# A change to a kernel

A Trainium2 kernel in raw Bass. Each change is traced through the code before it is run; then its result is given, and at the end why.

## The inputs

The reference program's inputs, by name, type and shape:

~~~text
x: float32 [3125, 128]
src: int32 [103125]
dst: int32 [103125]
edge_type_32: int32 [103125]
edge_weight1: float32 [103125, 1]
L0_gnn_W: float32 [128, 128]
L0_gnn_att_src: float32 [8, 16]
L0_gnn_att_dst: float32 [8, 16]
L0_gnn_bias: float32 [128]
L1_gnn_weight: float32 [8, 128, 128]
L1_gnn_w_comp: float32 [32, 8]
L1_gnn_loop_weight: float32 [128, 128]
L1_gnn_h_bias: float32 [128]
~~~

## The kernel

This version passes the check below. Parts that the changes do not touch are left out, as marked.

~~~python
from contextlib import ExitStack
import concourse.bass as bass
from concourse import mybir
P = 128
N, E, D, H, C, R, B = 3125, 103125, 128, 8, 16, 32, 8
TILE = 128
G = 8
SL = 4
NG = -(-(E - TILE * G) // (TILE * G * SL)) * SL + 1
T = NG * G
TT = T + SL * G
NI = (NG - 1) // SL
W0, S0 = 32, 4
W1, S1 = 16, 2
NB = -(-N // P)
NP = NB * P
CB = 5
NC = NB // CB
CW = CB * P
ROW0 = D + H
HW = D + 2 * H
SPREAD = 60.0
EPS = 1e-5
SLOPE = 0.2
VS = 14
M2 = 32 + H
def build(nc, x, src_t, dst_t, typ_t, wgt_t, w_att, att_src, att_dst, bias0, basis,
          w_comp, w_loop, bias1, out):
    f32, i32 = mybir.dt.float32, mybir.dt.int32
    ALU, ACT, AX = mybir.AluOpType, mybir.ActivationFunctionType, mybir.AxisListType
    ctx = ExitStack()
    with ctx:
        def sb(name, shape, dt=f32):
            return ctx.enter_context(nc.sbuf_tensor(name, shape, dt))
        def sem(name):
            return ctx.enter_context(nc.semaphore(name))
        table0 = nc.dram_tensor("table0", (NP, ROW0), f32, kind="Internal").ap()
        table1 = nc.dram_tensor("table1", (NP, D), f32, kind="Internal").ap()
        coef_row = nc.dram_tensor("coef_row", (TILE, B), f32, kind="Internal").ap()
# ... lines 40 to 57 left out
        ident = sb("ident", [P, P])
        iota_i = sb("iota_i", [P, W0], i32)
        iota = sb("iota", [P, W0])
        quad = sb("quad", [P, 4])
        head_of = sb("head_of", [P, H])
        head_to = sb("head_to", [H, P])
        pick = sb("pick", [M2, 2 * H])
        w_sb = sb("w_sb", [P, D])
        wT = sb("wT", [P, D])
# ... lines 67 to 74 left out
        bias0_b = sb("bias0_b", [P, D])
        bias1_b = sb("bias1_b", [P, D])
        eps_t = sb("eps_t", [P, 1])
        smax = sb("smax", [M2, 1])
        smin = sb("smin", [M2, 1])
        bad = sb("bad", [P, 4])
        mark = sb("mark", [P, 6])
        flag_f = sb("flag_f", [1, 1])
        flag = sb("flag", [1, 1], i32)
        stats = sb("stats", [P, CB, 6])
        mv = sb("mv", [P, CB, 2])
        nmr = sb("nmr", [P, CB])
        smc = sb("smc", [M2, 2, NC])
        rinv = sb("rinv", [P, CB])
        rstd = sb("rstd", [P, CB])
        work = sb("work", [P, SL * G * ROW0 + 3 * G * D])
        GW = SL * G * ROW0
        g0 = work[:, 0:GW].rearrange("p (s t f) -> p s t f", s=SL, t=G)
        msg = work[:, GW:GW + G * D].rearrange("p (t f) -> p t f", t=G)
        g1 = work[:, 0:SL * G * D].rearrange("p (s t f) -> p s t f", s=SL, t=G)
        sel1 = work[:, GW:GW + 2 * G * D].rearrange("p (s t b w) -> p s t b w", s=2, t=G, b=B)
        hc = work[:, 0:2 * CW].rearrange("p (s f) -> p s f", s=2)
        hcT = work[:, 2 * CW:3 * CW]
        tmp3 = work[:, 3 * CW:4 * CW].rearrange("p (b f) -> p b f", b=CB)
        stg = work[:, 4 * CW:5 * CW]
        dstg = work[0:H, 5 * CW:6 * CW]
        basei = big[:, 5 * NP:5 * NP + TT].bitcast(i32)
        dst_i = big[:, 5 * NP + TT:5 * NP + 2 * TT].bitcast(i32)
        typ_i = big[:, 5 * NP + 2 * TT:5 * NP + 3 * TT].bitcast(i32)
        chk = big[:, 6 * NP + NB * HW:6 * NP + NB * HW + TT]
        dst_f = hl[:, TT:2 * TT]
        base_f, clip0, clip1, real = (h1T[:, k * TT:k * TT + TT] if k < 3 else hl[:, 0:TT] for k in range(4))
        gz, gm, gp = (work[0:H, k * TILE:k * TILE + TILE] for k in range(3))
        hwT = work[:, GW + 3 * G * D - NP:GW + 3 * G * D]
        gcb = msg.rearrange("p t f -> p (t f)")
        aggc = work[:, 0:2 * B * P].rearrange("p (s b n) -> p s b n", s=2, b=B)
        pre = work[:, 2 * B * P:2 * B * P + 2 * P].rearrange("p (s n) -> p s n", s=2)
        outc = work[:, 2 * B * P + 2 * P:2 * B * P + 4 * P].rearrange("p (s n) -> p s n", s=2)
        first = sb("first", [1, TT], i32)
        idx = sb("idx", [P, SL, G], i32)
        oh = sb("oh", [P, 2, G, W0])
        ohT = sb("ohT", [P, 2, P])
        awin = sb("awin", [M2, 2, 4, W0])
        bdw = sb("bdw", [P, 2, 4, 2 * H])
        zt = sb("zt", [P, G, H])
        lt = sb("lt", [P, G, H])
        pt = sb("pt", [P, 2, G, H])
        oh1 = sb("oh1", [P, G, W1])
        coef = sb("coef", [P, G, B])
        pself = sb("pself", [P, NB, H])
        zself = sb("zself", [P, NB, H])
        lself = sb("lself", [P, NB, H])
        den_s = sb("den_s", [P, CB, H])
        rden = sb("rden", [P, CB, H])
        ps = ctx.enter_context(nc.psum_tensor("ps", [P, 8 * 512], f32))
        def at(start, size):
            return slice(start, start + size) if isinstance(start, int) else bass.ds(start, size)
        def bank(k, cols, off=0):
            return ps[:, k * 512 + off:k * 512 + off + cols]
        s_const = sem("s_const")
        s_edges = sem("s_edges")
# ... lines 136 to 153 left out
        s_prep = sem("s_prep")
        got0 = [sem(f"got0_{s}") for s in range(SL)]
        got1 = [sem(f"got1_{s}") for s in range(SL)]
        s_idx = sem("s_idx")
        s_oh = sem("s_oh")
        s_ohp = sem("s_ohp")
        s_ohT = sem("s_ohT")
        s_awin = sem("s_awin")
        s_winp = sem("s_winp")
        s_bdw = sem("s_bdw")
        s_ade = sem("s_ade")
        s_log = sem("s_log")
        s_p = sem("s_p")
        s_msg = sem("s_msg")
# ... lines 168 to 196 left out
        s_zero = sem("s_zero")
        s_fst = sem("s_fst")
        s_fp = sem("s_fp")
        s_fv = sem("s_fv")
        s_fo = sem("s_fo")
        s_out = [sem("s_out_a"), sem("s_out_b")]
        s_gv = sem("s_gv")
        s_gst = sem("s_gst")
        s_gt = sem("s_gt")
        s_ghw = sem("s_ghw")
        s_gz = sem("s_gz")
        s_gp = sem("s_gp")
        s_gb = sem("s_gb")
        s_gc = sem("s_gc")
        s_gw = sem("s_gw")
        s_gr = sem("s_gr")
        s_gu = sem("s_gu")
        block = ctx.enter_context(nc.Block())
        def pairs(eng, step):
            with eng.Fori(0, NC // 2) as i:
                step(i * 2, 0)
                step(i * 2 + 1, 1)
            step(NC - 1, 0)
        def last_chunk(c):
            return isinstance(c, int) and c == NC - 1
        def groups(eng, step):
            step(0, 0, 1)
            with eng.Fori(0, NI) as i:
                for k in range(1, SL + 1):
                    step(i * SL + k, k % SL, i + 1 + k // SL)
        CONST_DMAS = 11
        EDGE_DMAS = 5
        @block.sync
        def _(sp):
            sp.dma_start(xs[:, :].rearrange("p (b f) -> p b f", b=NB),
                         x.rearrange("(b p) f -> p b f", p=P)).then_inc(s_x, 16)
            sp.dma_start(w_sb[:], w_att).then_inc(s_const, 16)
# ... lines 234 to 247 left out
            with sp.Fori(0, NC) as c:
                sp.wait_ge(s_prjc, c + 1)
                sp.dma_start(table0[bass.ds(c * CW, CW), :].rearrange("(b p) f -> p b f", p=P),
                             hw[:, bass.ds(c * CB, CB), 0:ROW0]).then_inc(s_tab0, 16)
            sp.sem_inc(s_hfree, 2)
            def store_h1(c, s):
                sp.wait_ge(s_hc, c + NC + 1)
                sp.dma_start(table1[at(c * CW, CW), :].rearrange("(b p) f -> p b f", p=P),
                             hc[:, s].rearrange("p (b f) -> p b f", b=CB)).then_inc(s_tab1, 16)
                sp.wait_ge(s_tab1, c * 16 + 16)
                sp.sem_inc(s_hfree, 1)
            pairs(sp, store_h1)
            sp.wait_ge(s_flag, 1)
            general = sp.value_load(flag[0:1, 0:1], min_val=0, max_val=1)
            with sp.If(general > 0):
                with sp.Fori(0, T) as t:
                    sp.wait_ge(s_gc, t + 1)
                    sp.dma_start(coef_row, coef[:, 0, :]).then_inc(s_gw, 16)
                    sp.wait_ge(s_gw, t * 16 + 16)
                    sp.dma_start(msg.rearrange("p t f -> p (t f)"),
                                 coef_row.rearrange("(o e) b -> o (e b)", o=1)[0].partition_broadcast(P)
                                 ).then_inc(s_gr, 16)
            def store(n, s):
                sp.wait_ge(s_fo, n + 3)
                sp.dma_start(out[at(n * P, P), :],
                             outc[:, s, :]).then_inc(s_out[s], 16)
            with sp.Fori(0, NB // 2) as i:
                store(i * 2, 0)
                store(i * 2 + 1, 1)
            store(NB - 1, 0)
            sp.wait_ge(s_out[0], 16 * (NB // 2 + 1))
            sp.wait_ge(s_out[1], 16 * (NB // 2))
        @block.gpsimd
        def _(pool):
            nc.gpsimd.iota(iota_i[:], pattern=[[1, W0]], base=0, channel_multiplier=0).then_inc(s_gset, 1)
            nc.gpsimd.memset(ones[:], 1.0).then_inc(s_gset, 1)
            pool.wait_ge(s_gset, 2)
            nc.gpsimd.affine_select(out=ident[:], in_=ones[:], pattern=[[-1, P]], base=0, channel_multiplier=1,
# ... lines 286 to 290 left out
            nc.gpsimd.affine_select(out=head_to[:], in_=ones[0:H, :], pattern=[[1, P]], base=0,
                                    channel_multiplier=-C, compare_op=ALU.is_ge, fill=0.0).then_inc(s_gset, 1)
            nc.gpsimd.affine_select(out=pick[:, 0:H], in_=ones[0:M2, 0:H], pattern=[[-1, H]], base=0,
                                    channel_multiplier=1, compare_op=ALU.is_equal, fill=0.0).then_inc(s_gset, 1)
            nc.gpsimd.affine_select(out=pick[:, H:2 * H], in_=ones[0:M2, 0:H], pattern=[[-1, H]], base=-32,
                                    channel_multiplier=1, compare_op=ALU.is_equal, fill=0.0).then_inc(s_gset, 1)
            pool.wait_ge(s_gset, 8)
# ... lines 298 to 316 left out
            step = 5
            for loc, width, clipped in ((loc0, W0, clip0), (loc1, W1, clip1)):
                pool.wait_ge(s_gt0, step)
                nc.gpsimd.tensor_scalar(out=clipped, in0=loc[:], scalar1=0.0, scalar2=width - 1.0, op0=ALU.max,
# ... lines 321 to 334 left out
            def gathers(table, g, got, staged):
                def step(gi, s, nth):
                    pool.wait_ge(staged, gi + 1)
                    pool.nop(nofuse=True)
                    for t in range(G):
                        nc.gpsimd.indirect_dma_start(
                            out=g[:, s, t, :], out_offset=None, in_=table,
                            in_offset=bass.IndirectOffsetOnAxis(ap=idx[:, s, t:t + 1], axis=0),
                        ).then_inc(got[s], 16)
                groups(pool, step)
            pool.wait_ge(s_tab0, 16 * NC)
            with pool.If(general < 1):
                gathers(table0, g0, got0, s_idx)
            pool.wait_ge(s_tab1, 16 * NC)
            with pool.If(general < 1):
                gathers(table1, g1, got1, s_idx1)
        @block.scalar
        def _(act):
            def root(chunk):
                act.wait_ge(s_var, chunk + 1)
                nc.scalar.activation(rstd[:], mv[:, :, 1], ACT.Sqrt, bias=eps_t[:], scale=1.0).then_inc(s_sqrt, 1)
            def normalise(chunk, c, s):
                act.wait_ge(s_nmr, chunk + 1)
                for k in range(CB):
                    last = nc.scalar.activation(hc[:, s, k * D:k * D + D], xs[:, at(c * CW + k * D, D)], ACT.Relu,
                                                bias=nmr[:, k:k + 1], scale=rinv[:, k:k + 1])
                last.then_inc(s_hc, 1)
            def prepare(c, s):
                normalise(c, c, s)
                act.wait_ge(s_hcp, c + 1)
                nc.scalar.copy(hcT, bank(0, CW)).then_inc(s_hcT, 1)
                if not last_chunk(c):
                    root(c + 1)
                act.wait_ge(s_prj, c + 1)
                nc.scalar.copy(hw[:, at(c * CB, CB), :],
                               ps[:, 1024:1024 + CB * 256].rearrange("p (b f) -> p b f", b=CB)[:, :, 0:HW]
                               ).then_inc(s_prjc, 1)
# ... lines 372 to 378 left out
            def stage(gi, s, staged):
                nc.scalar.copy(idx[:, s, :], src_i[:, at(gi * G, G)]).then_inc(staged, 1)
            with act.If(general < 1):
                for k in range(SL):
                    stage(k, k, s_idx)
            with act.If(general > 0):
                with act.Fori(0, NC) as c:
                    nc.scalar.copy(stg.rearrange("p (b f) -> p b f", b=CB),
                                   hw[:, bass.ds(c * CB, CB), 0:D]).then_inc(s_gst, 1)
                    act.wait_ge(s_gt, c + 1)
                    nc.scalar.copy(hwT[:, bass.ds(c * CW, CW)], bank(0, CW)).then_inc(s_ghw, 1)
            act.wait_ge(s_slog, 1)
            nc.scalar.activation(pself[:], zself[:], ACT.Exp).then_inc(s_sp, 1)
            def windows(gi):
                for k in range(2):
                    n0 = act.value_load(first[0:1, at(gi * G + k * S0, 1)], min_val=0, max_val=N)
                    last = nc.scalar.copy(awin[:, k, :, :],
                                          winT[0:M2, bass.ds(n0, W0)].unsqueeze(1).to_broadcast([M2, 4, W0]))
                last.then_inc(s_awin, 1)
            def transposed(gi, ready, done):
                act.wait_ge(ready, gi + 1)
                nc.scalar.copy(ohT[:].rearrange("p s e -> p (s e)"), bank(0, 2 * P)).then_inc(done, 1)
            def attention(gi, s, nth):
                act.wait_ge(s_log, gi + 1)
                nc.scalar.activation(pt[:, s % 2], zt[:], ACT.Exp).then_inc(s_p, 1)
                windows(gi + 1)
                transposed(gi + 1, s_ohp, s_ohT)
                act.wait_ge(s_msg, gi + 1)
                stage(gi + SL, s, s_idx)
            with act.If(general < 1):
                act.wait_ge(s_prep, 1)
                windows(0)
                transposed(0, s_ohp, s_ohT)
                groups(act, attention)
            with act.If(general > 0):
                with act.Fori(0, T) as t:
                    act.wait_ge(s_gz, t + 1)
                    nc.scalar.activation(gp, gz, ACT.Exp).then_inc(s_gp, 1)
            act.wait_ge(s_l0, 1)
            def stage_sums(c):
                nc.scalar.copy(stg, aggT[:, at(c * CW, CW)]).then_inc(s_mst, 1)
                nc.scalar.copy(dstg, denT[0:H, at(c * CW, CW)]).then_inc(s_mst, 1)
            def second(c, s):
                root(c + NC)
                if not last_chunk(c):
                    act.wait_ge(s_mtp, c + 1)
                    stage_sums(c + 1)
                act.wait_ge(s_hfree, c + 1)
                normalise(c + NC, c, s)
                act.wait_ge(s_h1p, c + 1)
                nc.scalar.copy(hcT, bank(0, CW)).then_inc(s_h1T, 1)
                nc.scalar.copy(h1T[:, at(c * CW, CW)], bank(0, CW)).then_inc(s_h1T, 1)
                act.wait_ge(s_hlp, c + 1)
                nc.scalar.copy(hl[:, at(c * CW, CW)], bank(6, CW)).then_inc(s_hl, 1)
            stage_sums(0)
            pairs(act, second)
            def relational(gi, s, nth):
                transposed(gi + 1, s_oep, s_oeT)
                act.wait_ge(s_agg1, gi + 1)
                stage(gi + SL, s, s_idx1)
            with act.If(general < 1):
                for k in range(SL):
                    stage(k, k, s_idx1)
                transposed(0, s_oep, s_oeT)
                groups(act, relational)
            act.wait_ge(s_l1, 1)
            def stage_block(n, s):
                act.wait_ge(s_fp, n + 1)
                nc.scalar.copy(aggc[:, s], agg1[:, :, at(n * P, P)]).then_inc(s_fst, 1)
# ... lines 448 to 452 left out
        def _(dve):
            def statistics(chunk, c):
                for k in range(CB):
                    last = nc.vector.bn_stats(out=stats[:, k, :], in_=xs[:, at(c * CW + k * D, D)])
                last.then_inc(s_vs, 1)
                dve.wait_ge(s_vs, chunk * 2 + 1)
                dve.nop(nofuse=True)
                for k in range(CB):
                    last = nc.vector.bn_aggr(out=mv[:, k, :], in_=stats[:, k, :])
                last.then_inc(s_var, 1)
            def scales(chunk):
                dve.wait_ge(s_sqrt, chunk + 1)
                if not isinstance(chunk, int) or chunk:
                    dve.wait_ge(s_hc, chunk)
                nc.vector.reciprocal(rinv[:], rstd[:]).then_inc(s_vs, 1)
                dve.wait_ge(s_vs, chunk * 2 + 2)
                nc.vector.scalar_tensor_tensor(out=nmr[:], in0=mv[:, :, 0], scalar=-1.0, in1=rinv[:], op0=ALU.mult,
                                               op1=ALU.mult).then_inc(s_nmr, 1)
# ... lines 471 to 480 left out
            for k in range(2):
                nc.vector.tensor_tensor(out=att_m[:, k * H:k * H + H], in0=head_of[:],
                                        in1=att_c[:, k:k + 1].to_broadcast([P, H]), op=ALU.mult).then_inc(s_vset, 1)
            nc.vector.tensor_tensor(out=comp_bd[:], in0=quad[:].unsqueeze(2).to_broadcast([P, 4, B]),
                                    in1=comp4[:].unsqueeze(1).to_broadcast([P, 4, B]), op=ALU.mult).then_inc(s_vset, 1)
            nc.vector.tensor_copy(wcat[:, 0:D], w_sb[:]).then_inc(s_vset, 1)
            dve.wait_ge(s_pset, 1)
            nc.vector.tensor_copy(wT[:], bank(0, P)).then_inc(s_vset, 1)
            dve.wait_ge(s_pset, 2)
            nc.vector.tensor_copy(wcat[:, D:HW], bank(1, 2 * H)).then_inc(s_vset, 1)
            for k in (0, 32):
                nc.vector.tensor_copy(w_sc[:, k:k + H], bank(1, H, H)).then_inc(s_vset, 1)
                nc.vector.tensor_copy(w_sc[:, 64 + k:64 + k + H], bank(1, H)).then_inc(s_vset, 1)
            def prepare(c, s):
                if not last_chunk(c):
                    statistics(c + 1, c + 1)
                    scales(c + 1)
                dve.wait_ge(s_sc, c + 1)
                scores = bank(5, CW)
                nc.vector.tensor_reduce(out=smc[:, 0, at(c, 1)], in_=scores[64:64 + M2], axis=AX.X, op=ALU.max)
                nc.vector.tensor_reduce(out=smc[:, 1, at(c, 1)], in_=scores[64:64 + M2], axis=AX.X, op=ALU.min)
                nc.vector.tensor_copy(dscT[0:M2, at(c * CW, CW)], scores[0:M2])
                nc.vector.tensor_copy(sscT[0:M2, at(c * CW, CW)], scores[64:64 + M2]).then_inc(s_scc, 1)
# ... lines 504 to 512 left out
            dve.wait_ge(s_pset, 3)
            nc.vector.tensor_reduce(out=flag_f[:], in_=bank(7, 2)[0:1], axis=AX.X, op=ALU.add).then_inc(s_vset, 1)
            dve.wait_ge(s_vset, VS + 5)
            nc.vector.tensor_scalar(out=flag[:], in0=flag_f[:], scalar1=0.0, scalar2=None,
# ... lines 517 to 522 left out
            with dve.If(general > 0):
# ... lines 524 to 526 left out
                with dve.Fori(0, T) as t:
                    with dve.Fori(0, TILE) as e:
                        u = dve.value_load(src_t[bass.ds(e, 1), bass.ds(t, 1)], min_val=0, max_val=N - 1)
                        v = dve.value_load(dst_t[bass.ds(e, 1), bass.ds(t, 1)], min_val=0, max_val=N)
# ... lines 531 to 542 left out
            dve.wait_ge(s_self, 1)
            nc.vector.tensor_tensor(out=zself[:], in0=hw[:, :, D:ROW0], in1=hw[:, :, ROW0:HW],
                                    op=ALU.add).then_inc(s_sv, 1)
            dve.wait_ge(s_sv, 1)
            nc.vector.scalar_tensor_tensor(out=lself[:], in0=zself[:], scalar=SLOPE, in1=zself[:], op0=ALU.mult,
                                           op1=ALU.max).then_inc(s_sv, 1)
            dve.wait_ge(s_sv, 2)
            nc.vector.tensor_tensor(out=zself[:], in0=lself[:], in1=bank(7, NB * H).rearrange("p (b h) -> p b h", b=NB),
                                    op=ALU.subtract).then_inc(s_slog, 1)
            with dve.If(general > 0):
                dve.wait_ge(s_ghw, NC)
            dve.wait_ge(s_tab0, 16 * NC)
            dve.wait_ge(s_sp, 1)
            nc.vector.tensor_tensor(out=hw[:, :, 0:D].rearrange("p b (h c) -> p b h c", h=H),
                                    in0=hw[:, :, 0:D].rearrange("p b (h c) -> p b h c", h=H),
                                    in1=pself[:].unsqueeze(3).to_broadcast([P, NB, H, C]),
                                    op=ALU.mult).then_inc(s_sv, 1)
            xs3 = xs[:, :].rearrange("p (b f) -> p b f", b=NB)
            nc.vector.tensor_tensor(out=xs3, in0=xs3, in1=bias0_b[:].unsqueeze(1).to_broadcast([P, NB, D]),
                                    op=ALU.add).then_inc(s_sv, 1)
            def one_hot0(gi, s):
                nc.vector.tensor_tensor(
                    out=oh[:, s], in0=loc0[:, at(gi * G, G)].unsqueeze(2).to_broadcast([P, G, W0]),
                    in1=iota[:].unsqueeze(1).to_broadcast([P, G, W0]), op=ALU.is_equal).then_inc(s_oh, 1)
            def spread0(gi):
                dve.wait_ge(s_winp, gi + 1)
                nc.vector.tensor_tensor(
                    out=bdw[:], in0=bank(1, 4 * H).rearrange("p (k h) -> p k h", k=2).unsqueeze(2)
                    .to_broadcast([P, 2, 4, 2 * H]),
                    in1=quad[:].unsqueeze(1).unsqueeze(3).to_broadcast([P, 2, 4, 2 * H]),
                    op=ALU.mult).then_inc(s_bdw, 1)
            def add0(gi, s):
                n0 = [dve.value_load(first[0:1, at(gi * G + k * S0, 1)], min_val=0, max_val=N) for k in range(2)]
                dve.wait_ge(s_agg, gi + 1)
                for k in range(2):
                    dve.wait_ge(s_a0, gi * 4 + 2 * k + 1)
                    for table, part in ((aggT[:, bass.ds(n0[k], W0)], bank(3 + s, W0, k * W0)),
                                        (denT[0:H, bass.ds(n0[k], W0)], bank(5 + s, W0, k * W0)[0:H])):
                        nc.vector.tensor_tensor(out=table, in0=table, in1=part, op=ALU.add).then_inc(s_a0, 1)
            def attention(gi, s, nth):
                ade = bank(2, 2 * 4 * 2 * H).rearrange("p (t h) -> p t h", t=G)
                dve.wait_ge(got0[s], nth * (16 * G))
                dve.wait_ge(s_ade, gi + 1)
                nc.vector.tensor_tensor(out=zt[:], in0=g0[:, s, :, D:ROW0], in1=ade[:, :, 0:H],
                                        op=ALU.add).then_inc(s_v0, 1)
                dve.wait_ge(s_v0, gi * 3 + 1)
                nc.vector.scalar_tensor_tensor(out=lt[:], in0=zt[:], scalar=SLOPE, in1=zt[:], op0=ALU.mult,
                                               op1=ALU.max).then_inc(s_v0, 1)
                dve.wait_ge(s_v0, gi * 3 + 2)
                nc.vector.tensor_tensor(out=lt[:], in0=lt[:], in1=ade[:, :, H:2 * H],
                                        op=ALU.subtract).then_inc(s_v0, 1)
                dve.wait_ge(s_v0, gi * 3 + 3)
                nc.vector.tensor_scalar(out=zt[:], in0=lt[:], scalar1=0.0, scalar2=None,
                                        op0=ALU.min).then_inc(s_log, 1)
                one_hot0(gi + 1, 1 - s % 2)
                dve.wait_ge(s_p, gi + 1)
                nc.vector.tensor_tensor(
                    out=msg.rearrange("p t (h c) -> p t h c", h=H),
                    in0=g0[:, s, :, 0:D].rearrange("p t (h c) -> p t h c", h=H),
                    in1=pt[:, s % 2].unsqueeze(3).to_broadcast([P, G, H, C]), op=ALU.mult).then_inc(s_msg, 1)
                spread0(gi + 1)
                if not isinstance(gi, int):
                    add0(gi - 1, 1 - s % 2)
            with dve.If(general < 1):
                nc.vector.memset(mark[:, 5:6], 0.0).then_inc(s_a0, 1)
                one_hot0(0, 0)
                spread0(0)
                groups(dve, attention)
                add0(NG - 1, 0)
                dve.wait_ge(s_a0, 4 * NG + 1)
            with dve.If(general > 0):
                dve.wait_ge(s_prep, 1)
                nc.vector.scalar_tensor_tensor(out=maxT[0:M2, :], in0=maxT[0:M2, :], scalar=SLOPE,
                                               in1=maxT[0:M2, :], op0=ALU.mult, op1=ALU.max).then_inc(s_gv, 1)
                dve.wait_ge(s_gv, 1)
                dve.sem_clear(s_gv)
                with dve.Fori(0, T) as t:
                    with dve.Fori(0, TILE) as e:
                        u = dve.value_load(src_t[bass.ds(e, 1), bass.ds(t, 1)], min_val=0, max_val=N - 1)
                        v = dve.value_load(dst_t[bass.ds(e, 1), bass.ds(t, 1)], min_val=0, max_val=N)
                        nc.vector.tensor_tensor(out=gz[:, bass.ds(e, 1)], in0=sscT[0:H, bass.ds(u, 1)],
                                                in1=dscT[0:H, bass.ds(v, 1)], op=ALU.add)
                        nc.vector.tensor_copy(gm[:, bass.ds(e, 1)], maxT[0:H, bass.ds(v, 1)]).then_inc(s_gv, 1)
                    dve.wait_ge(s_gv, TILE)
                    nc.vector.scalar_tensor_tensor(out=gz, in0=gz, scalar=SLOPE, in1=gz, op0=ALU.mult,
                                                   op1=ALU.max).then_inc(s_gv, 1)
                    dve.wait_ge(s_gv, TILE + 1)
                    nc.vector.tensor_tensor(out=gz, in0=gz, in1=gm, op=ALU.subtract).then_inc(s_gz, 1)
                    dve.wait_ge(s_gb, t + 1)
                    dve.nop(nofuse=True)
                    dve.sem_clear(s_gv)
                    with dve.Fori(0, TILE) as e:
                        u = dve.value_load(src_t[bass.ds(e, 1), bass.ds(t, 1)], min_val=0, max_val=N - 1)
                        v = dve.value_load(dst_t[bass.ds(e, 1), bass.ds(t, 1)], min_val=0, max_val=N)
# ... lines 637 to 646 left out
            def second(c, s):
                cb = at(c * CB, CB)
                xv = xs[:, at(c * CW, CW)].rearrange("p (b f) -> p b f", b=CB)
                den = bank(3, CB * H).rearrange("p (b h) -> p b h", b=CB)
                num = bank(4, CW).rearrange("p (b f) -> p b f", b=CB)
                t4 = tmp3.rearrange("p b (h c) -> p b h c", h=H)
                dve.wait_ge(s_mtp, c + 1)
# ... lines 654 to 657 left out
                dve.wait_ge(s_vm, c * 5 + 3)
                nc.vector.tensor_tensor(out=t4, in0=t4, in1=rden[:].unsqueeze(3).to_broadcast([P, CB, H, C]),
                                        op=ALU.mult).then_inc(s_vm, 1)
                dve.wait_ge(s_vm, c * 5 + 4)
# ... lines 662 to 670 left out
            def select1(gi, s):
                nc.vector.tensor_tensor(
                    out=oh[:, 0], in0=typ_f[:, at(gi * G, G)].unsqueeze(2).to_broadcast([P, G, R]),
                    in1=iota[:].unsqueeze(1).to_broadcast([P, G, R]), op=ALU.is_equal).then_inc(s_oe, 1)
                if not (isinstance(gi, int) and gi == 0):
                    dve.wait_ge(s_sel, gi)
                nc.vector.tensor_tensor(
                    out=oh1[:], in0=loc1[:, at(gi * G, G)].unsqueeze(2).to_broadcast([P, G, W1]),
                    in1=iota[:, 0:W1].unsqueeze(1).to_broadcast([P, G, W1]), op=ALU.is_equal).then_inc(s_v1, 1)
                dve.wait_ge(s_cop, gi + 1)
                nc.vector.tensor_tensor(
                    out=coef[:], in0=bank(1, G * B).rearrange("p (t b) -> p t b", t=G),
                    in1=wgt[:, at(gi * G, G)].unsqueeze(2).to_broadcast([P, G, B]), op=ALU.mult).then_inc(s_v1, 1)
                dve.wait_ge(s_v1, gi * 2 + 2)
                nc.vector.tensor_tensor(
                    out=sel1[:, s], in0=oh1[:].unsqueeze(2).to_broadcast([P, G, B, W1]),
                    in1=coef[:].unsqueeze(3).to_broadcast([P, G, B, W1]), op=ALU.mult).then_inc(s_sel, 1)
            def relational(gi, s, nth):
                select1(gi + 1, 1 - s % 2)
# ... lines 690 to 704 left out
            with dve.If(general > 0):
                with dve.Fori(0, T) as t:
                    nc.vector.tensor_tensor(out=oh[:, 0, 0, :], in0=typ_f[:, bass.ds(t, 1)].to_broadcast([P, R]),
                                            in1=iota[:], op=ALU.is_equal).then_inc(s_oe, 1)
                    dve.wait_ge(s_oep, t + 1)
                    nc.vector.tensor_copy(ohT[0:R, 0, :], bank(0, P)[0:R]).then_inc(s_oeT, 1)
                    dve.wait_ge(s_cop, t + 1)
                    nc.vector.tensor_tensor(out=coef[:, 0, :], in0=bank(1, B),
# ... lines 713 to 715 left out
                    dve.nop(nofuse=True)
                    with dve.Fori(0, TILE) as e:
                        u = dve.value_load(src_t[bass.ds(e, 1), bass.ds(t, 1)], min_val=0, max_val=N - 1)
                        v = dve.value_load(dst_t[bass.ds(e, 1), bass.ds(t, 1)], min_val=0, max_val=N)
                        nc.vector.scalar_tensor_tensor(
                            out=agg1[:, :, bass.ds(v, 1)].rearrange("p b o -> p (b o)"), in0=gcb[:, bass.ds(e * B, B)],
                            scalar=h1T[:, bass.ds(u, 1)],
                            in1=agg1[:, :, bass.ds(v, 1)].rearrange("p b o -> p (b o)"), op0=ALU.mult,
# ... lines 724 to 730 left out
            def finish(n, s, stores):
                dve.wait_ge(s_fp, n + 3)
                if stores is not None:
                    dve.wait_ge(s_out[s], stores)
                blk = at(n * P, P)
                nc.vector.tensor_tensor(out=pre[:, s, :], in0=hl[:, blk], in1=bank(3 + s, D),
                                        op=ALU.add).then_inc(s_fv, 1)
                dve.wait_ge(s_fv, n + 1)
                nc.vector.scalar_tensor_tensor(out=outc[:, s, :], in0=pre[:, s, :], scalar=0.0, in1=xs[:, blk],
                                               op0=ALU.max, op1=ALU.add).then_inc(s_fo, 1)
# ... lines 741 to 747 left out
        def _(pe):
            mm, tr = nc.tensor.matmul, nc.tensor.transpose
            def cols(at, n, rows=P):
                return ps[0:rows, at:at + n]
            def blocks(src, col):
                for k in range(CB):
                    last = tr(cols(col + k * P, P), src[:, k * P:k * P + P], ident[:])
                return last
            pe.wait_ge(s_const, 16 * CONST_DMAS)
            pe.wait_ge(s_gset, 3)
            tr(cols(0, P), w_sb[:], ident[:]).then_inc(s_pset, 1)
            pe.wait_ge(s_vset, 9)
            mm(cols(512, 2 * H), wT[:], att_m[:], start=True, stop=True).then_inc(s_pset, 1)
            pe.wait_ge(s_vset, VS)
            def prepare(c, s):
                pe.wait_ge(s_hc, c + 1)
                blocks(hc[:, s], 0).then_inc(s_hcp, 1)
                pe.wait_ge(s_hcT, c + 1)
                for k in range(CB):
                    last = mm(cols(1024 + k * 256, HW), hcT[:, k * P:k * P + P], wcat[:], start=True, stop=True)
                last.then_inc(s_prj, 1)
                pe.wait_ge(s_scc, c + 1)
                for lo, hi in ((0, 512), (512, CW)):
                    last = mm(cols(5 * 512 + lo, hi - lo, 64 + M2), w_sc[:], hcT[:, lo:hi], start=True, stop=True)
                last.then_inc(s_sc, 1)
            pairs(pe, prepare)
            pe.wait_ge(s_vset, VS + 4)
            mm(cols(7 * 512, 2, 1), ones[:, 0:1], bad[:, 0:2], start=True, stop=True).then_inc(s_pset, 1)
            pe.wait_ge(s_flag, 1)
            general = pe.value_load(flag[0:1, 0:1], min_val=0, max_val=1)
            with pe.If(general > 0):
                with pe.Fori(0, NC) as c:
                    pe.wait_ge(s_gst, c + 1)
                    blocks(stg, 0).then_inc(s_gt, 1)
            pe.wait_ge(s_prep, 1)
            for b in range(NB):
                last = tr(cols(7 * 512 + b * H, H), winT[32:M2, b * P:b * P + P], ident[32:M2, 32:M2])
            last.then_inc(s_self, 1)
            def turn(gi, s, ready, done):
                pe.wait_ge(ready, gi + 1)
                for k in range(2):
                    last = tr(cols(k * P, P), oh[:, s, k * 4:k * 4 + 4, :].rearrange("p t w -> p (t w)"), ident[:])
                last.then_inc(done, 1)
            def window0(gi):
                pe.wait_ge(s_awin, gi + 1)
                for k in range(2):
                    last = mm(cols(512 + k * 2 * H, 2 * H), awin[:, k].rearrange("p q w -> p (q w)"), pick[:],
                              start=True, stop=True)
                last.then_inc(s_winp, 1)
            def scores0(gi):
                pe.wait_ge(s_ohT, gi + 1)
                pe.wait_ge(s_bdw, gi + 1)
                for k in range(2):
                    last = mm(cols(1024 + k * 8 * H, 8 * H), ohT[:, k, :], bdw[:, k].rearrange("p q h -> p (q h)"),
                              start=True, stop=True)
                last.then_inc(s_ade, 1)
            def attention(gi, s, nth):
                turn(gi + 1, 1 - s % 2, s_oh, s_ohp)
                window0(gi + 1)
                pe.wait_ge(s_msg, gi + 1)
                for k in range(2):
                    for j in range(S0):
                        t = k * S0 + j
                        mm(cols((3 + s % 2) * 512 + k * W0, W0), msg[:, t, :], oh[:, s % 2, t, :], start=(j == 0),
                           stop=(j == S0 - 1))
                    for j in range(S0):
                        t = k * S0 + j
                        last = mm(cols((5 + s % 2) * 512 + k * W0, W0, H), pt[:, s % 2, t, :], oh[:, s % 2, t, :],
                                  start=(j == 0), stop=(j == S0 - 1))
                last.then_inc(s_agg, 1)
                scores0(gi + 1)
            with pe.If(general < 1):
                turn(0, 0, s_oh, s_ohp)
                window0(0)
                scores0(0)
                groups(pe, attention)
            with pe.If(general > 0):
                with pe.Fori(0, T) as t:
                    pe.wait_ge(s_gp, t + 1)
                    mm(cols(0, TILE), head_to[:], gp, start=True, stop=True).then_inc(s_gb, 1)
            def sums(c):
                pe.wait_ge(s_mst, c * 2 + 2)
                blocks(stg, 4 * 512)
                for k in range(CB):
                    last = tr(cols(3 * 512 + k * H, H), dstg[:, k * P:k * P + P], ident[0:H, 0:H])
                last.then_inc(s_mtp, 1)
            def second(c, s):
                if not last_chunk(c):
                    pe.wait_ge(s_vm, c * 5 + 4)
                    sums(c + 1)
                pe.wait_ge(s_hc, c + NC + 1)
                blocks(hc[:, s], 0).then_inc(s_h1p, 1)
                pe.wait_ge(s_h1T, c * 2 + 1)
                for k in range(CB):
                    mm(cols(6 * 512 + k * P, P), hcT[:, k * P:k * P + P], loop_sb[:], start=True, stop=False)
                    last = mm(cols(6 * 512 + k * P, P), ones[0:1, :], bias1_b[0:1, :], start=False, stop=True)
                last.then_inc(s_hlp, 1)
            sums(0)
            pairs(pe, second)
            pe.wait_ge(s_h1T, 2 * NC)
            def coefs1(gi):
                turn(gi, 0, s_oe, s_oep)
                pe.wait_ge(s_oeT, gi + 1)
                for k in range(2):
                    last = mm(cols(512 + k * 4 * B, 4 * B), ohT[:, k, :], comp_bd[:].rearrange("p q b -> p (q b)"),
                              start=True, stop=True)
                last.then_inc(s_cop, 1)
            def relational(gi, s, nth):
                coefs1(gi + 1)
                pe.wait_ge(s_sel, gi + 1)
                pe.wait_ge(got1[s], nth * (16 * G))
                for t in range(G):
                    last = mm(cols((2 + s % 2) * 512 + t // S1 * B * W1, B * W1), g1[:, s, t, :],
                              sel1[:, s % 2, t].rearrange("p b w -> p (b w)"), start=(t % S1 == 0),
                              stop=(t % S1 == S1 - 1))
                last.then_inc(s_agg1, 1)
# ... lines 864 to 866 left out
            with pe.If(general > 0):
                with pe.Fori(0, T) as t:
                    pe.wait_ge(s_oe, t + 1)
                    tr(cols(0, P, R), oh[:, 0, 0, :], ident[:]).then_inc(s_oep, 1)
                    pe.wait_ge(s_oeT, t + 1)
                    mm(cols(512, B), ohT[0:R, 0, :], comp4[0:R, :], start=True, stop=True).then_inc(s_cop, 1)
            for _ in range(2):
                pe.sem_inc(s_fp, 1)
            def product(n, s):
                pe.wait_ge(s_fst, n + 1)
                pe.wait_ge(s_fo, n + 1)
                for b in range(B):
                    last = mm(cols((3 + s) * 512, D), aggc[:, s, b, :], basis_sb[:, b, :], start=(b == 0),
                              stop=(b == B - 1))
                last.then_inc(s_fp, 1)
# ... lines 882 to 885 left out
def kernel(x, src, dst, edge_type_32, edge_weight1, L0_gnn_W, L0_gnn_att_src, L0_gnn_att_dst, L0_gnn_bias,
# ... lines 887 to 890 left out
    def tiles(a, pad, n):
        full = np.full(n * TILE, pad, a.dtype)
        full[:E] = a.reshape(-1)
        return np.ascontiguousarray(full.reshape(n, TILE).T)
    xp = np.zeros((NP, D), x.dtype)
    xp[:N] = x
# ... lines 897 to 904 left out
    args = [nc.dram_tensor(k, v.shape, mybir.dt.from_np(v.dtype), kind="ExternalInput").ap()
            for k, v in arrays.items()]
    out = nc.dram_tensor("out", (NP, D), mybir.dt.float32, kind="ExternalOutput").ap()
# ... lines 908 to 911 left out
~~~

## The check

Each version is built for the chip and then run in the instruction-level simulator with its race detector on. The run must end, and the outputs must be finite and agree with the reference within bounds. A version can fail by a data race, a semaphore race, a deadlock, NaN or inf, wrong values, a read of memory that it has not written, or a refusal by the build. The simulator fills memory that was never written with NaN and refuses most reads of bytes that still belong to an earlier tile.

## Change 1, to the kernel above

~~~diff
--- before.py
+++ after.py
@@ -90,7 +90,7 @@
         work = sb("work", [P, SL * G * ROW0 + 3 * G * D])
         GW = SL * G * ROW0
         g0 = work[:, 0:GW].rearrange("p (s t f) -> p s t f", s=SL, t=G)
-        msg = work[:, GW:GW + G * D].rearrange("p (t f) -> p t f", t=G)
+        msg = work[:, GW:GW + 2 * G * D].rearrange("p (s t f) -> p s t f", s=2, t=G)
         g1 = work[:, 0:SL * G * D].rearrange("p (s t f) -> p s t f", s=SL, t=G)
         sel1 = work[:, GW:GW + 2 * G * D].rearrange("p (s t b w) -> p s t b w", s=2, t=G, b=B)
         hc = work[:, 0:2 * CW].rearrange("p (s f) -> p s f", s=2)
@@ -106,7 +106,7 @@
         base_f, clip0, clip1, real = (h1T[:, k * TT:k * TT + TT] if k < 3 else hl[:, 0:TT] for k in range(4))
         gz, gm, gp = (work[0:H, k * TILE:k * TILE + TILE] for k in range(3))
         hwT = work[:, GW + 3 * G * D - NP:GW + 3 * G * D]
-        gcb = msg.rearrange("p t f -> p (t f)")
+        gcb = work[:, GW:GW + TILE * B]
         aggc = work[:, 0:2 * B * P].rearrange("p (s b n) -> p s b n", s=2, b=B)
         pre = work[:, 2 * B * P:2 * B * P + 2 * P].rearrange("p (s n) -> p s n", s=2)
         outc = work[:, 2 * B * P + 2 * P:2 * B * P + 4 * P].rearrange("p (s n) -> p s n", s=2)
@@ -212,6 +212,8 @@
         s_gr = sem("s_gr")
         s_gu = sem("s_gu")
         block = ctx.enter_context(nc.Block())
+        def ade(par):
+            return bank(7 if par else 2, 2 * 4 * 2 * H)
         def pairs(eng, step):
             with eng.Fori(0, NC // 2) as i:
                 step(i * 2, 0)
@@ -264,7 +266,7 @@
                     sp.wait_ge(s_gc, t + 1)
                     sp.dma_start(coef_row, coef[:, 0, :]).then_inc(s_gw, 16)
                     sp.wait_ge(s_gw, t * 16 + 16)
-                    sp.dma_start(msg.rearrange("p t f -> p (t f)"),
+                    sp.dma_start(gcb,
                                  coef_row.rearrange("(o e) b -> o (e b)", o=1)[0].partition_broadcast(P)
                                  ).then_inc(s_gr, 16)
             def store(n, s):
@@ -399,16 +401,19 @@
                 act.wait_ge(ready, gi + 1)
                 nc.scalar.copy(ohT[:].rearrange("p s e -> p (s e)"), bank(0, 2 * P)).then_inc(done, 1)
             def attention(gi, s, nth):
+                transposed(gi + 1, s_ohp, s_ohT)
                 act.wait_ge(s_log, gi + 1)
                 nc.scalar.activation(pt[:, s % 2], zt[:], ACT.Exp).then_inc(s_p, 1)
-                windows(gi + 1)
-                transposed(gi + 1, s_ohp, s_ohT)
+                act.wait_ge(s_winp, gi + 2)
+                windows(gi + 2)
                 act.wait_ge(s_msg, gi + 1)
                 stage(gi + SL, s, s_idx)
             with act.If(general < 1):
                 act.wait_ge(s_prep, 1)
                 windows(0)
                 transposed(0, s_ohp, s_ohT)
+                act.wait_ge(s_winp, 1)
+                windows(1)
                 groups(act, attention)
             with act.If(general > 0):
                 with act.Fori(0, T) as t:
@@ -564,10 +569,10 @@
                 nc.vector.tensor_tensor(
                     out=oh[:, s], in0=loc0[:, at(gi * G, G)].unsqueeze(2).to_broadcast([P, G, W0]),
                     in1=iota[:].unsqueeze(1).to_broadcast([P, G, W0]), op=ALU.is_equal).then_inc(s_oh, 1)
-            def spread0(gi):
+            def spread0(gi, s):
                 dve.wait_ge(s_winp, gi + 1)
                 nc.vector.tensor_tensor(
-                    out=bdw[:], in0=bank(1, 4 * H).rearrange("p (k h) -> p k h", k=2).unsqueeze(2)
+                    out=bdw[:], in0=bank(1, 4 * H, 64 * s).rearrange("p (k h) -> p k h", k=2).unsqueeze(2)
                     .to_broadcast([P, 2, 4, 2 * H]),
                     in1=quad[:].unsqueeze(1).unsqueeze(3).to_broadcast([P, 2, 4, 2 * H]),
                     op=ALU.mult).then_inc(s_bdw, 1)
@@ -580,33 +585,33 @@
                                         (denT[0:H, bass.ds(n0[k], W0)], bank(5 + s, W0, k * W0)[0:H])):
                         nc.vector.tensor_tensor(out=table, in0=table, in1=part, op=ALU.add).then_inc(s_a0, 1)
             def attention(gi, s, nth):
-                ade = bank(2, 2 * 4 * 2 * H).rearrange("p (t h) -> p t h", t=G)
+                one_hot0(gi + 1, 1 - s % 2)
+                spread0(gi + 1, 1 - s % 2)
+                dst = ade(s % 2).rearrange("p (t h) -> p t h", t=G)
                 dve.wait_ge(got0[s], nth * (16 * G))
                 dve.wait_ge(s_ade, gi + 1)
-                nc.vector.tensor_tensor(out=zt[:], in0=g0[:, s, :, D:ROW0], in1=ade[:, :, 0:H],
+                nc.vector.tensor_tensor(out=zt[:], in0=g0[:, s, :, D:ROW0], in1=dst[:, :, 0:H],
                                         op=ALU.add).then_inc(s_v0, 1)
                 dve.wait_ge(s_v0, gi * 3 + 1)
                 nc.vector.scalar_tensor_tensor(out=lt[:], in0=zt[:], scalar=SLOPE, in1=zt[:], op0=ALU.mult,
                                                op1=ALU.max).then_inc(s_v0, 1)
                 dve.wait_ge(s_v0, gi * 3 + 2)
-                nc.vector.tensor_tensor(out=lt[:], in0=lt[:], in1=ade[:, :, H:2 * H],
+                nc.vector.tensor_tensor(out=lt[:], in0=lt[:], in1=dst[:, :, H:2 * H],
                                         op=ALU.subtract).then_inc(s_v0, 1)
                 dve.wait_ge(s_v0, gi * 3 + 3)
                 nc.vector.tensor_scalar(out=zt[:], in0=lt[:], scalar1=0.0, scalar2=None,
                                         op0=ALU.min).then_inc(s_log, 1)
-                one_hot0(gi + 1, 1 - s % 2)
                 dve.wait_ge(s_p, gi + 1)
                 nc.vector.tensor_tensor(
-                    out=msg.rearrange("p t (h c) -> p t h c", h=H),
+                    out=msg[:, s % 2].rearrange("p t (h c) -> p t h c", h=H),
                     in0=g0[:, s, :, 0:D].rearrange("p t (h c) -> p t h c", h=H),
                     in1=pt[:, s % 2].unsqueeze(3).to_broadcast([P, G, H, C]), op=ALU.mult).then_inc(s_msg, 1)
-                spread0(gi + 1)
                 if not isinstance(gi, int):
                     add0(gi - 1, 1 - s % 2)
             with dve.If(general < 1):
                 nc.vector.memset(mark[:, 5:6], 0.0).then_inc(s_a0, 1)
                 one_hot0(0, 0)
-                spread0(0)
+                spread0(0, 0)
                 groups(dve, attention)
                 add0(NG - 1, 0)
                 dve.wait_ge(s_a0, 4 * NG + 1)
@@ -788,38 +793,39 @@
                 for k in range(2):
                     last = tr(cols(k * P, P), oh[:, s, k * 4:k * 4 + 4, :].rearrange("p t w -> p (t w)"), ident[:])
                 last.then_inc(done, 1)
-            def window0(gi):
+            def window0(gi, s):
                 pe.wait_ge(s_awin, gi + 1)
                 for k in range(2):
-                    last = mm(cols(512 + k * 2 * H, 2 * H), awin[:, k].rearrange("p q w -> p (q w)"), pick[:],
+                    last = mm(cols(512 + 64 * s + k * 2 * H, 2 * H), awin[:, k].rearrange("p q w -> p (q w)"), pick[:],
                               start=True, stop=True)
                 last.then_inc(s_winp, 1)
-            def scores0(gi):
+            def scores0(gi, s):
                 pe.wait_ge(s_ohT, gi + 1)
                 pe.wait_ge(s_bdw, gi + 1)
                 for k in range(2):
-                    last = mm(cols(1024 + k * 8 * H, 8 * H), ohT[:, k, :], bdw[:, k].rearrange("p q h -> p (q h)"),
+                    last = mm(ade(s)[:, k * 8 * H:k * 8 * H + 8 * H], ohT[:, k, :], bdw[:, k].rearrange("p q h -> p (q h)"),
                               start=True, stop=True)
                 last.then_inc(s_ade, 1)
             def attention(gi, s, nth):
                 turn(gi + 1, 1 - s % 2, s_oh, s_ohp)
-                window0(gi + 1)
+                scores0(gi + 1, 1 - s % 2)
+                window0(gi + 2, s % 2)
                 pe.wait_ge(s_msg, gi + 1)
                 for k in range(2):
                     for j in range(S0):
                         t = k * S0 + j
-                        mm(cols((3 + s % 2) * 512 + k * W0, W0), msg[:, t, :], oh[:, s % 2, t, :], start=(j == 0),
+                        mm(cols((3 + s % 2) * 512 + k * W0, W0), msg[:, s % 2, t, :], oh[:, s % 2, t, :], start=(j == 0),
                            stop=(j == S0 - 1))
                     for j in range(S0):
                         t = k * S0 + j
                         last = mm(cols((5 + s % 2) * 512 + k * W0, W0, H), pt[:, s % 2, t, :], oh[:, s % 2, t, :],
                                   start=(j == 0), stop=(j == S0 - 1))
                 last.then_inc(s_agg, 1)
-                scores0(gi + 1)
             with pe.If(general < 1):
                 turn(0, 0, s_oh, s_ohp)
-                window0(0)
-                scores0(0)
+                window0(0, 0)
+                scores0(0, 0)
+                window0(1, 1)
                 groups(pe, attention)
             with pe.If(general > 0):
                 with pe.Fori(0, T) as t:
~~~

### Trace

1. The diff, hunk by hunk.
   - `msg` becomes two slots of G*D=1024 columns at GW in `work`.
   - `gcb` becomes `work[:, GW:GW + TILE * B]`, 1024 columns.
   - New helper `ade(par)`: bank 7 if par is 1, else bank 2, 128 columns.
   - SP: the general-path DMA writes `gcb`.
   - ACT `attention`: `transposed(gi + 1)` moves first, and `windows(gi + 2)` follows a new wait `s_winp >= gi + 2`. The prologue gains `windows(1)` behind `s_winp >= 1`.
   - DVE: `spread0(gi, s)` reads bank 1 at offset 64*s. `one_hot0(gi + 1)` and `spread0(gi + 1)` move to the top of `attention`, scores are read from `ade(s % 2)`, and `msg` is slotted.
   - PE: `window0(gi, s)` writes bank 1 at offset 64*s, and `scores0(gi, s)` writes `ade(s)`. In `attention` the order becomes turn(gi+1), scores0(gi+1), window0(gi+2), then the aggregation. The prologue gains `window0(1, 1)`.

2. Sizes. E - 1024 = 102101, and divided by 4096 and rounded up that is 25, so NG = 101, NI = 25, T = 808, TT = 840. Two `msg` slots take 2048 of the 3072 columns after GW, so they fit. `gcb` covers the same 1024 columns as the old `msg`, so the general path addresses the same bytes. The largest new `first` index is 102*8+4 = 820, inside 840. The lines that fill `first` are left out, so its padding values are not judged.

3. Do the semaphore counts meet? ACT increments `s_awin` for windows 0, 1, then 2..102: 103 in all. PE's last `window0(102, 0)` waits for 103. PE increments `s_winp` for windows 0, 1, 2..102. ACT at gi=100 waits for 102, which window0(101) at gi=99 supplies. These agree.

4. Can the engines lock? At gi=0 DVE gives one_hot0(1) (`s_oh`=2). PE turn(1) gives `s_ohp`=2, and ACT transposed(1) gives `s_ohT`=2. DVE spread0(1) needs `s_winp`=2, given by the prologue's window0(1,1), whose `s_awin`=2 comes from windows(1). scores0(1) then runs. DVE's `s_ade >= 1` was met by scores0(0), so log(0), exp(0) and windows(2) follow, and window0(2) gets `s_awin`=3. msg(0) needs only `s_p`=1. A middle trip at gi=50 has the same chain: its scores0(50) and window0(51) were issued during gi=49. No cycle appears.

5. `bdw` has one slot. Can spread0(gi+1) overwrite it under scores0(gi)? spread0(gi+1) waits `s_winp >= gi + 2`, raised by window0(gi+1), which PE issues after scores0(gi). The Trainium skill's TensorE page says MATMULs start and complete in program order, so scores0(gi) is finished. At gi=0, window0(1,1) likewise follows scores0(0,0). Held safe.

6. `ohT` and bank 0: transposed(gi+1) waits for turn(gi+1), issued after scores0(gi), the reader of `ohT`. turn(gi+1) follows scores0(gi), which waited for `s_ohT >= gi + 1`, the end of the ACT read of bank 0. Both are ordered.

7. `awin`: windows(gi+2) waits `s_winp >= gi + 2`, so window0(gi+1) has read it. Bank 1: window0(gi+2) writes while DVE might read the other offset in the same bank. PE first passed `s_bdw >= gi + 2` inside scores0(gi+1), so spread0(gi+1) has finished reading. No bank conflict there.

8. Banks 2 and 7: scores0(gi+1) writes the bank DVE read at gi-1. It needs `s_bdw >= gi + 2`, from a DVE instruction after DVE waited `s_v0` for the last score read of gi-1. Bank 7's earlier use, the self logits, is read before `s_slog`, whose exp raises `s_sp`, awaited by DVE ahead of the edge loop. Both are closed.

9. `oh` has two slots. Who reads the slot that one_hot0(gi+1) writes? Its target is `1 - s % 2`, the slot of gi-1. The aggregation of gi-1 reads `oh[:, s % 2, t, :]` there, after `pe.wait_ge(s_msg, gi)`. Formerly one_hot0(gi+1) came after `dve.wait_ge(s_ade, gi + 1)`, and scores0(gi) was issued behind that aggregation, so the wait covered it. Now one_hot0 precedes that wait, and scores0(gi) has also moved ahead of the aggregation. A replacement order has to be found elsewhere.

10. By hand at gi=1, s=1. DVE runs `one_hot0(2, 0)`, writing `oh[:, 0]`.
    - DVE's earlier waits are `s_winp`>=1 and >=2, `got0[0]`, `s_ade`>=1, `s_v0`>=1..3 and `s_p`>=1.
    - gi=0 is an int, so `add0` is skipped there and no `s_agg` wait has occurred.
    - msg(0) raises `s_msg` to 1, and DVE's next instruction is one_hot0(2,0).
    - That same `s_msg`=1 releases PE's aggregation of group 0, 16 matmuls whose moving operand is `oh[:, 0, t, :]`.
    - The `s_winp`>=2 increment comes from window0(1,1), `s_ade`>=1 from scores0(0,0), both ahead of the aggregation on PE. Neither says anything of it.

    So the write and the reads run side by side with nothing between them.

11. Does a later trip gain an order? At gi=50, DVE ended gi=49 with `add0(48, ...)`, which waits `s_agg >= 49`: the aggregation of group 48. one_hot0(51, 1) writes slot 1, read by the aggregation of group 49, which raises `s_agg` to 50. That is one short. At gi=100 the same holds: s=0, slot 1, group 99's reads, `s_agg` known only to 99. The hazard recurs in every trip from gi=1 on.

12. The other double buffers. msg(gi) and exp(gi) overwrite slot s%2, last read by the aggregation of gi-2. The end of DVE's gi-1 waits `s_agg >= gi - 1`, which covers exactly that, directly for msg(gi) and through `s_log` for exp(gi). `zt` is rewritten after `s_p >= gi`. The partial-sum banks 3+par and 5+par are rewritten only after msg(gi), which follows add0(gi-2). These hold; only `oh` loses its guard.

13. Weighing. No operand looks illegal and no deadlock is found. The one fault is the unordered DVE write of `oh[:, 0]` by one_hot0(2, 0) against the TensorE reads by group 0's aggregation. It is met in the first loop trip, and both sides are released by the same msg(0). The race detector should report it before values are compared. The forecast is a data race.

Verdict before the run: it fails with a data race (chance of passing: 3 in 100).

### Result

The version failed with a data race.

~~~text
RaceCondition: Single-core race (core 0)
READ(oh) without proper synchronization with prior op WRITE(oh) which is DVE instruction #120, but this READ is only synchronized with DVE instructions through #119.
Prior Instruction I-1752 : DVE TensorTensor out=[dt.float32@oh_set:[[512, 128], [1, 256]]] in=[dt.float32@loc0_set:R[DVE_tmp_1761][[840, 128], [1, 8], [0, 32]], dt.float32@iota_set:[[32, 128], [0, 8], [1, 32]]] op=AluOpType.is_equal  update:S[s_oh]++1
Current Instruction I-3417 :  PE Matmult wait:S[s_msg]>=1 out=[dt.float32@ps_set+1536:[[4096, 128], [1, 32]]] in=[dt.float32@oh_set:[[512, 128], [1, 32]], dt.float32@work_set+4352:[[7424, 128], [1, 128]]] start_tensor_calc=True stop_tensor_calc=False tile_size=(128, 128) tile_position=(0, 0) 
~~~

## Trying a fix

Steps 9 to 11 found it. I-1752, register-addressed and at `oh` offset 0, is `one_hot0(2, 0)`, DVE #120. I-3417, with `s_msg`>=1, `ps` offset 1536 (bank 3) and `work` offset 4352 (GW), is group 0's first aggregation matmul, ordered only through #119.

~~~diff
--- before.py
+++ after.py
@@ -586,4 +586,6 @@
                         nc.vector.tensor_tensor(out=table, in0=table, in1=part, op=ALU.add).then_inc(s_a0, 1)
             def attention(gi, s, nth):
+                if not isinstance(gi, int):
+                    dve.wait_ge(s_agg, gi)
                 one_hot0(gi + 1, 1 - s % 2)
                 spread0(gi + 1, 1 - s % 2)
~~~

`s_agg` reaching gi means group gi-1's last aggregation matmul is complete, so its reads of the slot precede the new write; gi=0 meets an unused slot. The risk is a deadlock: that aggregation needs msg(gi-1), scores0(gi) and window0(gi+1), all supplied during trip gi-1, before the wait, so no cycle forms. `add0` already waits for the same count later. The remaining doubt is a hidden fault in left-out lines, such as the `first` padding read by windows(102). Chance of passing: 90 in 100.

The patched version passed the check.

The pass bears out the missing order: `s_agg` at gi shows that group gi-1's aggregation has read the slot, and no deadlock or second fault appeared. It does not show a chip's behaviour, as the patched version was not run on one. The patch cures the race but gives up overlap: DVE's `one_hot0(gi + 1)`, `spread0(gi + 1)` and logits now wait for group gi-1's aggregation. More `oh` slots would be another remedy.

## Why change 1 failed

The deciding rule, from the Trainium skill's architecture page, is that engines run in parallel and meet only through semaphores.

In the passing kernel the write followed `dve.wait_ge(s_ade, gi + 1)`, and PE issued `scores0(gi)` after the aggregation of group gi-1, so that wait covered the reads. A chip is exposed too (not run).

The trace in hindsight. The forecast was right. Step 10 decided it. Step 11 recounts correctly: at gi=50 the last wait gives `s_agg`>=49 where group 49's reads need 50, and at gi=100 it gives 99 where 100 is needed. NG=101, 103 increments of `s_awin` and 16 matmuls also hold.

The failure stops at the first pair, so it does not settle steps 5 to 8 and 12 for the later trips. The patched version keeps those orders, and its pass supports them in the simulator, though its added wait gives some of them more order than the change did. Step 2 left the filling of `first` open, as those lines are not printed.

To carry over. When a producer is hoisted above a wait, or the instruction signalling that wait moves ahead of a buffer's reader, recount for each buffer slot which semaphore value still proves that its last reader finished. If that proof lags by one group, two slots are too few without a further wait.
